# A change to a kernel

A Trainium2 kernel in raw Bass. Each change is traced through the code before it is run; then its result is given, and at the end why.

## The inputs

From the reference program:

~~~python
kernel_name = 'mk_decoder_preln_d1_seqx_r2_c53a22'
~~~

The reference program's inputs, by name, type and shape:

~~~text
x: float32 [8, 224, 512]
ctx_1024: float32 [8, 750, 512]
mask_BxS2_bk0: bool [8, 750]
L0_attn_qkv_w: float32 [768, 512]
L0_attn_qkv_alpha: float32 [768, 1]
L0_attn_bias_q: float32 [1, 16, 1, 1]
L0_attn_bias_k: float32 [1, 16, 1, 1]
L0_attn_q_alpha: float32 [1, 16, 1, 1]
L0_attn_q_zp: float32 [1, 16, 1, 1]
L0_attn_k_alpha: float32 [1, 16, 1, 1]
L0_attn_k_zp: float32 [1, 16, 1, 1]
L0_attn_v_alpha: float32 [1, 16, 1, 1]
L0_attn_v_zp: float32 [1, 16, 1, 1]
L0_attn_attn_alpha: float32 [1, 16, 1, 1]
L0_attn_attn_zp: float32 [1, 16, 1, 1]
L0_attn_proj_w: float32 [512, 256]
L0_attn_proj_b: float32 [512]
L0_attn_proj_alpha: float32 [512, 1]
L0_xattn_Wq: float32 [512, 32]
L0_xattn_bq: float32 [32]
L0_xattn_Wk: float32 [512, 32]
L0_xattn_bk: float32 [32]
L0_xattn_Wv: float32 [512, 32]
L0_xattn_bv: float32 [32]
L0_xattn_Wout: float32 [512, 512]
L0_xattn_bout: float32 [512]
L0_ffn_gamma: float32 [512]
L0_ffn_beta: float32 [512]
L0_ffn_Wr: float32 [512, 8]
L0_ffn_br: float32 [8]
L0_ffn_W1: float32 [8, 512, 2048]
L0_ffn_b1: float32 [8, 2048]
L0_ffn_W2: float32 [8, 2048, 512]
L0_ffn_b2: float32 [8, 512]
~~~

## The kernel

This version passes the check below. Parts that the changes do not touch are left out, as marked.

~~~python
from contextlib import ExitStack
import concourse.bass as bass
from concourse import mybir
F32 = mybir.dt.float32
F16 = mybir.dt.float16
BF16 = mybir.dt.bfloat16
I32 = mybir.dt.int32
U32 = mybir.dt.uint32
U8 = mybir.dt.uint8
ALU = mybir.AluOpType
ACT = mybir.ActivationFunctionType
AX = mybir.AxisListType
# ... lines 13 to 18 left out
class Uses:
# ... lines 20 to 25 left out
    def before(self, name, n):
        return n * self.per_batch[self.bank[name]] + self.nth[name]
    def upto(self, name, n):
        return n * self.per_batch[self.bank[name]] + self.nth[name] + 1
def decoder_layer(nc, A, out, scr):
    BATCH, SEQ, DIM = A["x"].shape
# ... lines 32 to 37 left out
    TILES = BATCH * 2
# ... lines 39 to 42 left out
    KC = 6
# ... lines 44 to 47 left out
    assert PT == 112 and KT == 125 and DIM == 512 and HD == 16 and XD == 32 and EXPERTS == 8
    SLOT = 128
    PICKS = 2 * BATCH * SEQ
# ... lines 51 to 53 left out
    CAP = BATCH * SLICE
    CAP_TILES = CAP // SLOT
    assert SLICE > SEQ and CAP % SLOT == 0
    FC = FF // 128
    PIECE = C4 * 128 + DIM
    RING = 4
    NSTAGE = 2
    EACH = 2
# ... lines 62 to 77 stand in the diff
        if q < ATT:
            order.append((("s", q), q % SRING))
        if 3 <= q < ATT + 3:
            order.append((("pt", q - 3), 2 + (q - 3) % 2))
        if q in (4, 12):
            order.append((("o", q // 8), 4))
        if q in (13, 21):
            order.append((("oT", q // 8 - 1), 3))
# ... lines 86 to 91 left out
    U = Uses(order)
    with ExitStack() as ctx:
        def sb(name, shape, dt):
            return ctx.enter_context(nc.sbuf_tensor(name, shape, dt))
        def sem(name):
            return ctx.enter_context(nc.semaphore(name))
        B = [ctx.enter_context(nc.psum_tensor(f"bank{i}", [128, 512], F32)) for i in range(8)]
        filled = [sem(f"filled{i}") for i in range(8)]
        drained = [sem(f"drained{i}") for i in range(8)]
# ... lines 101 to 144 left out
        mask8 = sb("mask8", [BATCH * KC, KT], U8)
        maskf = sb("maskf", [BATCH * KC, KT], F32)
        mbias = sb("mbias", [KT, BATCH * KC], F32)
# ... lines 148 to 153 left out
        class Region:
            def __init__(self, whole):
                self.whole, self.at = whole, 0
            def take(self, parts, n, dt=F32):
                words = n if dt in (F32, I32, U32) else (n + 1) // 2
                t = self.whole[0:parts, self.at:self.at + words]
                self.at += words
                assert self.at <= self.whole.shape[1], self.at
                return t if dt == F32 else t.bitcast(dt)
        lent = Region(w_exp[:, 1].rearrange("p a f n -> p (a f n)").bitcast(F32))
        ctx_in = lent.take(KT, KC * DIM).rearrange("p (k c) -> p k c", k=KC)
        ctxT = lent.take(128, C4 * CTX).rearrange("p (c k) -> p c k", c=C4)
        x_in = lent.take(PT, 2 * DIM).rearrange("p (j c) -> p j c", j=2)
        xn = lent.take(PT, 2 * DIM).rearrange("p (j c) -> p j c", j=2)
        xh = lent.take(128, C4 * SEQ, F16).rearrange("p (c t) -> p c t", c=C4)
        xl = lent.take(128, C4 * SEQ, F16).rearrange("p (c t) -> p c t", c=C4)
        kvT = lent.take(2 * XD, CTX)
        raw_at, q_at = lent.at, KC * DIM
        uq = lent.take(128, OC * SEQ).rearrange("p (o t) -> p o t", o=OC)
        Pb = lent.take(128, PRING * 2 * SEQ).rearrange("p (r h t) -> p r h t", r=PRING, h=2)
        Eb = lent.take(128, PRING * 2 * SEQ).rearrange("p (r h t) -> p r h t", r=PRING, h=2)
        x2n = lent.take(PT, 2 * DIM).rearrange("p (j c) -> p j c", j=2)
        x2T = lent.take(128, C4 * SEQ).rearrange("p (c t) -> p c t", c=C4)
        o32 = lent.take(PT, CH)
        oT = lent.take(128, CH // 128 * PT).rearrange("p (c t) -> p c t", c=CH // 128)
        work = sb("work", [128, WORK_WORDS], F32)
        own = Region(work[:, :])
# ... lines 181 to 186 left out
        late = Region(w_exp[:, 0, 0, EARLY:FC].rearrange("p f n -> p (f n)").bitcast(F32))
        E2 = late.take(128, KC * SEQ).rearrange("p (k t) -> p k t", k=KC)
        late = Region(w_exp[:, 0, 1, EARLY:FC].rearrange("p f n -> p (f n)").bitcast(F32))
# ... lines 190 to 193 left out
        qes, qos, kTs, vTs = [[tokens_last(r) for r in (own, late)] for _ in range(4)]
        vNs, vzs = [[tokens_first(r) for r in (own, late)] for _ in range(2)]
# ... lines 196 to 205 left out
        vr = own.take(PT, 2)
# ... lines 207 to 217 left out
        mx = own.take(PT, ATT * 2).rearrange("p (q h) -> p q h", h=2)
        nb = own.take(PT, ATT * 2).rearrange("p (q h) -> p q h", h=2)
        sums = own.take(PT, ATT * 2).rearrange("p (q h) -> p q h", h=2)
        ssa = own.take(PT, ATT * 2).rearrange("p (q h) -> p q h", h=2)
        ra = own.take(PT, ATT * 2).rearrange("p (q h) -> p q h", h=2)
# ... lines 223 to 231 left out
        prep = Region(lent.whole[:, raw_at:])
        qkv_raw = prep.take(128, OC * DIM).rearrange("p (t c) -> p t c", t=OC)
        wout_raw = prep.take(128, XREP * XD // 128 * DIM).rearrange("p (t c) -> p t c", t=DIM // 128)
        proj_raw = prep.take(128, DIM // 128 * CH).rearrange("p (t c) -> p t c", t=DIM // 128)
        prep2 = Region(lent.whole[:, q_at:q_at + C4 * CTX])
        qkv_int = prep2.take(128, OC * DIM, F16).rearrange("p (t c) -> p t c", t=OC)
        proj_int = prep2.take(128, DIM // 128 * CH).rearrange("p (t c) -> p t c", t=DIM // 128)
        ffn = Region(work[:, :])
        xg = ffn.take(128, 2 * DIM, F16)
        xgT = ffn.take(128, 8 * 128, F16).rearrange("p (c t) -> p c t", c=8)
        h32 = ffn.take(128, 2 * 512).rearrange("p (r n) -> p r n", r=2)
        hTh = ffn.take(128, FC * 128, F16).rearrange("p (f t) -> p f t", f=FC)
        hTl = ffn.take(128, FC * 128, F16).rearrange("p (f t) -> p f t", f=FC)
        ysb = ffn.take(128, DIM)
        more_stage = [ffn.take(128, PIECE) for _ in range(RING - NSTAGE)]
        allp = ffn.take(PT, TILES * 2 * EXPERTS).rearrange("p (t k e) -> p t k e", t=TILES, k=2)
        posy = ffn.take(PT, TILES * 2).rearrange("p (t k) -> p t k", t=TILES)
        total = ffn.take(PT, EXPERTS)
        tot_i = ffn.take(PT, EXPERTS, I32)
        tl = ffn.take(PT, EXPERTS)
        ends = [ffn.take(PT, EXPERTS) for _ in range(2)]
        base = ffn.take(PT, EXPERTS)
        shift = ffn.take(PT, EXPERTS)
        zsel = ffn.take(EXPERTS, EXPERTS)
        zsum = ffn.take(EXPERTS, 1)
        NTAB = FFN_TILES + 2
        tile_no = ffn.take(1, NTAB * EXPERTS).rearrange("p (t e) -> p t e", e=EXPERTS)
        past = ffn.take(1, NTAB * EXPERTS).rearrange("p (t e) -> p t e", e=EXPERTS)
        skip = ffn.take(1, EXPERTS)
        tile_f = ffn.take(1, NTAB)
        NOUT = 4
        fin = Region(work[:, :])
        y0 = fin.take(PT, NOUT * DIM).rearrange("p (r c) -> p r c", r=NOUT)
        y1 = fin.take(PT, NOUT * DIM).rearrange("p (r c) -> p r c", r=NOUT)
        rs = fin.take(PT, NOUT * DIM).rearrange("p (r c) -> p r c", r=NOUT)
        oo = fin.take(PT, NOUT * DIM).rearrange("p (r c) -> p r c", r=NOUT)
        crow = fin.take(2 * EXPERTS, DIM)
        coefT = stage[0:2 * EXPERTS].rearrange("p s n -> p (s n)")[:, 0:TILES * PT].rearrange("p (t n) -> p t n", t=TILES)
        coef = sb("coef", [PT, TILES, 2 * EXPERTS], F32)
        ssum = sb("ssum", [PT, TILES], F32)
        pos = sb("pos", [PT, TILES, 2], U32)
        posf = sb("posf", [PT, TILES, 2], F32)
        taken = sb("taken", [PT, EXPERTS], F32)
        first_place = sb("first_place", [PT, EXPERTS], F32)
        xg_tile = sb("xg_tile", [1, FFN_TILES + 2], I32)
        zero_at = sb("zero_at", [EXPERTS, 1], U32)
# ... lines 278 to 283 stand in the diff
        prep_p = sem("prep_p")
        ctx_loaded = sem("ctx_loaded")
        x_loaded = sem("x_loaded")
        stats = [sem(f"stats{k}") for k in range(4)]
        eps_added = [sem(f"eps_added{k}") for k in range(4)]
        rstd_ready = [sem(f"rstd_ready{k}") for k in range(4)]
        normed = [sem(f"normed{k}") for k in range(4)]
# ... lines 291 to 305 left out
        res_ready = sem("res_ready")
# ... lines 307 to 320 left out
        place_drained = sem("place_drained")
# ... lines 322 to 341 left out
        b2_loaded = sem("b2_loaded")
        coef_filled = sem("coef_filled")
        coefT_ready = sem("coefT_ready")
        res_loaded = [sem(f"res_loaded{r}") for r in range(NOUT)]
        y_gathered = [sem(f"y_gathered{r}") for r in range(NOUT)]
        c_filled = sem("c_filled")
        c_drained = sem("c_drained")
        route = sem("route")
# ... lines 350 to 356 stand in the diff
        x_rows = A["x"].rearrange("b (j p) c -> p b j c", p=PT)
        ctx_rows = A["ctx"].rearrange("b (k p) c -> p b k c", p=KT)
        res_rows = scr["res"].rearrange("(b j p) c -> p b j c", p=PT, j=2)
        res_all = scr["res"].rearrange("(t p) c -> p t c", p=PT)
        out_all = out.rearrange("(t p) c -> p t c", p=PT)
        xg_slices = scr["xg"].rearrange("(e b h p) c -> p e (b h) c", e=EXPERTS, b=BATCH, h=2)
        xg_all = scr["xg"].rearrange("(t p) c -> p t c", p=SLOT)
# ... lines 364 to 379 left out
        def wait_apart(eng, *waits):
            waits = [(s, eng.to_reg(value)) for s, value in waits]
            eng.wait_ge(loaded, LOADED)
            for s, value in waits:
                eng.wait_ge(s, value)
# ... lines 385 to 406 left out
        ]
        for i, name in enumerate(("q_alpha", "q_zp", "k_alpha", "k_zp", "v_alpha", "v_zp", "bias_q", "bias_k")):
            loads.append((headp[:, i:i + 1], A[name].rearrange("a h b c -> h (a b c)")))
        for i, name in enumerate(("attn_alpha", "attn_zp", "v_alpha", "q_alpha", "k_alpha")):
            loads.append((rowp[:, i, :], over(A[name].rearrange(by_head), PT)))
        LOADED = 16 * len(loads)
        def splits(n):
# ... lines 414 to 449 stand in the diff
                with nc.allow_non_contiguous_dma(reason="small parameter vectors"):
                    sp.dma_start(dst, src).then_inc(loaded, 16)
            def load_x(n):
                sp.dma_start(x_in.unsqueeze(1), x_rows[:, bass.ds(n, 1)]).then_inc(x_loaded, 16)
            def load_ctx(n):
                sp.dma_start(ctx_in.unsqueeze(1), ctx_rows[:, bass.ds(n, 1)]).then_inc(ctx_loaded, 16)
            def load_residual(n):
                sp.dma_start(xpb.unsqueeze(1), x_rows[:, bass.ds(n, 1)]).then_inc(xr_loaded, 16)
            def store_batch(n, b):
                sp.wait_ge(res_ready, n + 1)
                sp.dma_start(res_rows[:, bass.ds(n, 1)], x1s[b].unsqueeze(1)).then_inc(res_stored, 16)
            def load_early(i):
                for k in range(EACH):
                    sp.wait_ge(split_done, i)
                    load_piece(sp, 0, i + k, k)
            def fill_zeros(n, b):
                if not (isinstance(n, int) and n == 0):
                    sp.wait_ge(scattered, 64 * (n - 1))
# ... lines 468 to 476 stand in the diff
                    load_ctx(n + 1)
# ... lines 478 to 485 stand in the diff
                    load_residual(n + 1)
            load_x(0)
            load_ctx(0)
            load_residual(0)
            sp.wait_ge(consts, CONSTS)
            sp.dma_start(y_all[:, FEWEST_TILES:], zeros16[:, :].bitcast(F32).unsqueeze(1).to_broadcast(
# ... lines 492 to 504 stand in the diff
                sp.wait_ge(split_done, EARLY)
                if f % RING >= NSTAGE:
                    sp.wait_ge(scattered, 64 * BATCH)
                load_piece(sp, 0, f, f % RING)
            sp.wait_ge(res_stored, 16 * BATCH)
            with sp.Fori(1, EXPERTS) as e:
                with sp.Fori(0, FC // RING) as i:
# ... lines 512 to 527 left out
        def _(pool):
# ... lines 529 to 565 left out
            def rstd_of(k, n):
                wait_apart(pool, (stats[k], n + 1))
                g.tensor_scalar(ve[:, k], mv[:, k, :, 1], EPS_LN, None, ALU.add).then_inc(eps_added[k], 1)
                pool.wait_ge(eps_added[k], n + 1)
                g.tensor_tensor(rstd[:, k], ve[:, k], powm[0:PT, :], ALU.pow).then_inc(rstd_ready[k], 1)
            def split_piece(w, e, f):
                k = f % RING
                before = EARLY // NSTAGE if k < NSTAGE else 0
                i = before + e * (FC // RING) + f // RING - EARLY // RING
# ... lines 575 to 578 left out
            def project(q, n, b):
                if q == LN_AT:
                    rstd_of(0, n)
            def context(q, n, b):
                pass
            def early(q, n, b):
# ... lines 585 to 589 left out
                if q in (15, 23):
# ... lines 591 to 593 left out
                    pool.wait_ge(drained[U.bank[u]], U.upto(u, n))
                    j = q // 8 - 1
                    g.tensor_tensor(x1s[b][:, j], x1s[b][:, j], xpb[:, j], ALU.add).then_inc(x1_ready, 1)
            def late(q, n, b):
                q -= 1
                if 0 <= q < ATT:
                    if q >= PRING:
                        u = ("pt", q - PRING)
                        pool.wait_ge(filled[U.bank[u]], U.upto(u, n))
                    wait_apart(pool, (ra_ready, n * ATT + q + 1))
                    for h in range(2):
                        H = 2 * (q % 8) + h
                        last = g.tensor_scalar(Pb[0:PT, q % PRING, h], Eb[0:PT, q % PRING, h],
                                               ra[:, q, h:h + 1], zH[:, H:H + 1], ALU.mult, ALU.add)
                    last.then_inc(affine_done, 1)
            def cross(q, n, b):
                if q == 0:
# ... lines 611 to 640 stand in the diff
            for i in range(EARLY, FC):
                split_piece(w_exp[:, 0], 0, i)
            def split_expert(e, place, first):
                if not first:
                    wait_apart(pool, (y_filled, first_tile(pool, e - 1)))
                for f in range(FC):
                    split_piece(w_exp[:, place], e, f)
            split_expert(1, 1, True)
            pool.wait_ge(routed, 1)
            with pool.Fori(1, EXPERTS // 2) as m:
                for place in range(2):
                    split_expert(2 * m + place, place, False)
# ... lines 653 to 665 left out
        def _(act):
# ... lines 667 to 669 left out
            def open_(u, n):
                act.wait_ge(filled[U.bank[u]], U.upto(u, n))
                return B[U.bank[u]]
            def copy_out(u, n, dst, src):
                act.wait_ge(filled[U.bank[u]], U.upto(u, n))
                s.activation(dst, src, ACT.Copy).then_inc(drained[U.bank[u]], 1)
            def project(q, n, b):
                if q in XT_AT:
                    j = XT_AT[q]
# ... lines 679 to 681 left out
                if q in QKV_AT:
                    p = QKV_AT[q]
# ... lines 684 to 687 left out
                    last.then_inc(drained[7], 1)
                if q == VN_AT:
                    copy_out("vN", n, vNs[b], B[7][0:PT, 0:CH].bitcast(F16).rearrange("p (j c) -> p j c", j=2))
            def context(q, n, b):
                if q in CTXT_AT and CTXT_AT[q] % 2 == 0:
                    k = CTXT_AT[q]
                    copy_out(("ctxT", k), n, ctxT[:, :, k * KT:(k + 1) * KT],
                             B[6][:, 0:4 * KT].rearrange("p (c t) -> p c t", c=C4))
                if q in KV_AT:
                    h = KV_AT[q]
                    bank = open_(("kv", h), n)
                    s.activation(kvT[:, h * CTX // 2:(h + 1) * CTX // 2], bank[0:2 * XD, 0:CTX // 2], ACT.Identity,
                                 bias=bkv[:, 0:1], accum_out=ksum[:, h:h + 1]).then_inc(drained[6], 1)
                if q == KVN_AT:
                    copy_out("kvN", n, kvN[:, :, 0:2 * XD], B[6][0:KT, 0:KC * 2 * XD].rearrange("p (k d) -> p k d", k=KC))
            def early(q, n, b):
                if 4 <= q < ATT + 4 and q % 2 == 0:
                    u = ("pt", q - 4)
                    if q - 4 >= PRING:
                        act.wait_ge(av_done, n * ATT + q - 4 - PRING + 1)
                    bank = open_(u, n)
                    s.activation(ptb[:, (q - 4) % PRING].rearrange("p k h t -> p (k h t)"), bank[0:PT, 0:4 * PT],
                                 ACT.Identity, bias=nmagic[0:PT, 0:1]).then_inc(drained[U.bank[u]], 1)
                if q in (14, 22):
                    copy_out(("oT", q // 8 - 1), n, oT, B[3][:, 0:2 * PT].rearrange("p (c t) -> p c t", c=2))
            def late(q, n, b):
                if q < ATT:
                    u = ("s", q)
                    act.wait_ge(nb_ready, n * ATT + q + 1)
                    if q >= PRING:
                        act.wait_ge(affine_done, n * ATT + q - PRING + 1)
# ... lines 719 to 724 left out
                    last.then_inc(drained[U.bank[u]], 1)
            def cross(q, n, b):
                if q in SPLIT_AT and splits(n):
                    k = SPLIT_AT[q]
                    act.wait_ge(piece_loaded[k], 32 * (n + 1))
                    s.activation(w_exp[:, 0, 0, bass.ds(EACH * n + k, 1), :], stage[:, k:k + 1, :], ACT.Copy)\
                        .then_inc(high_done, 1)
                if q == 2:
                    copy_out(("x2T", 0), n, x2T[:, :, 0:PT], B[5][:, 0:4 * PT].rearrange("p (c t) -> p c t", c=C4))
                if q == 4:
                    bank = open_("q2", n)
                    s.activation(q2, bank[0:XD, 0:SEQ], ACT.Identity, bias=bq2[:, 0:1]).then_inc(drained[5], 1)
                if q == 8:
                    copy_out("qn", n, qn, B[5][0:XD, 0:SEQ])
                if 9 <= q < 12:
                    a = q - 9
                    bank = open_(("st", a), n)
                    for k in (2 * a, 2 * a + 1):
                        last = s.activation(E2[0:KT, k], bank[0:KT, k % 2 * SEQ:(k % 2 + 1) * SEQ], ACT.Exp,
                                            bias=mbias[:, bass.ds(n * KC + k, 1)])
# ... lines 745 to 757 stand in the diff
                                            accum_out=psum8[:, j:j + 1])
# ... lines 759 to 765 stand in the diff
                act.wait_ge(zero_filled[b], 16 * BATCH)
            def load_xg(i):
                at = act.value_load(xg_tile[0:1, bass.ds(i, 1)], min_val=0, max_val=EXPERTS * CAP_TILES - 1)
                act.dma_start(xg.unsqueeze(1), xg_all[:, bass.ds(at, 1)]).then_inc(xg_loaded, 16)
            load_xg(0)
            act.wait_ge(xT_filled, 1)
            load_xg(1)
# ... lines 773 to 792 left out
        def _(pe):
            t = nc.tensor
            def close(mm, u):
                mm.then_inc(filled[U.bank[u]], 1)
            def open_(u, n):
                pe.wait_ge(drained[U.bank[u]], U.before(u, n))
                return B[U.bank[u]]
# ... lines 800 to 805 left out
            t.transpose(B[1][0:KT, 0:BATCH * KC], maskf[:, :], ident[0:BATCH * KC, 0:BATCH * KC]).then_inc(prep_p, 1)
# ... lines 807 to 821 left out
            def project(q, n, b):
                if q in XT_AT:
                    j = XT_AT[q]
# ... lines 825 to 830 left out
                if q in QKV_AT:
                    p = QKV_AT[q]
# ... lines 833 to 839 left out
                if q == VN_AT:
# ... lines 841 to 847 left out
            def context(q, n, b):
                if q in CTXT_AT:
                    k = CTXT_AT[q]
# ... lines 851 to 857 left out
                if q in KV_AT:
                    h = KV_AT[q]
# ... lines 860 to 864 left out
                if q == KVN_AT:
                    wait_apart(pe, (drained[6], U.before("kvN", n)), (kvc_ready, n + 1))
# ... lines 867 to 870 left out
                if q == COV_AT:
# ... lines 872 to 875 left out
            def early(q, n, b):
                pass
            def late(q, n, b):
                if q == 0:
                    pe.wait_ge(qkv_ready, n + 1)
                if q < ATT:
# ... lines 882 to 888 left out
                if 3 <= q < ATT + 3:
                    bank = open_(("pt", q - 3), n)
                    pe.wait_ge(p_ready, n * ATT + q - 3 + 1)
                    for k in range(2):
                        for h in range(2):
                            last = t.transpose(bank[0:PT, (2 * k + h) * PT:(2 * k + h + 1) * PT],
                                               Pb[0:PT, (q - 3) % PRING, h, k * PT:(k + 1) * PT], ident[0:PT, 0:PT])
                    close(last, ("pt", q - 3))
                if 4 <= q < ATT + 4:
                    r = q - 4
                    if r == 0:
                        pe.wait_ge(drained[7], U.upto("vN", n))
# ... lines 901 to 907 stand in the diff
                        H = 2 * (r % 8) + h
                        for k in range(2):
                            last = t.matmul(B[4][0:PT, H * HD:(H + 1) * HD], ptb[:, r % PRING, k, h],
                                            vNs[b][:, k, H * HD:(H + 1) * HD], start=(H == 0 and k == 0), stop=False,
                                            skip_group_check=True)
                    last.then_inc(av_done, 1)
                    if r % 8 == 7:
# ... lines 915 to 919 left out
                if q in (13, 21):
                    j = q // 8 - 1
                    pe.wait_ge(drained[4], U.upto(("o", j), n))
# ... lines 923 to 926 left out
                if q in (14, 22):
                    j = q // 8 - 1
                    bank = open_(("pj", j), n)
                    pe.wait_ge(drained[3], U.upto(("oT", j), n))
# ... lines 931 to 933 left out
            def cross(q, n, b):
# ... lines 935 to 947 left out
                if q == 5:
                    wait_apart(pe, (drained[5], U.before("y", n)), (drained[6], U.upto("C", n)))
# ... lines 950 to 976 left out
                    close(last, "av")
                if q == 13:
                    bank = open_("hT", n)
                    for j in range(2):
                        last = t.transpose(bank[0:XD, j * PT:(j + 1) * PT], hd[:, j], ident[0:PT, 0:PT])
                    close(last, "hT")
                if q in (14, 15):
# ... lines 984 to 998 stand in the diff
                            last = t.matmul(bank[0:PT, j * EXPERTS:(j + 1) * EXPERTS], x2T[:, c, j * PT:(j + 1) * PT], wr[:, c, :],
                                            start=(c == 0), stop=(c == C4 - 1))
                    close(last, "lg")
            def place(q, n, b):
                if q == 1:
                    pe.wait_ge(batch_marked, n + 1)
# ... lines 1005 to 1011 stand in the diff
                                     start=(i == 0), stop=(i == j))
# ... lines 1013 to 1019 stand in the diff
                for c in range(8):
                    last = t.transpose(B[4][:, :].bitcast(F16)[:, c * 128:(c + 1) * 128], xg[:, c * 128:(c + 1) * 128], ident16[:, :])
                last.then_inc(xT_filled, 1)
            for i in range(8):
                pe.wait_ge(drained[i], BATCH * U.per_batch[i])
            pe.wait_ge(place_drained, BATCH)
            pe.wait_ge(routed, 1)
            transpose_xg(0)
            with pe.Fori(0, EXPERTS // 2) as m:
                for place in range(2):
                    e, w = 2 * m + place, w_exp[:, place]
# ... lines 1031 to 1063 left out
        def _(dve):
            v = nc.vector
            class Chain:
                def __init__(self, s, n, per_batch):
                    self.s, self.base, self.k = s, n * per_batch, 0
                def __call__(self, ins, plain=False):
                    self.k += 1
                    ins.then_inc(self.s, 1)
                    if plain:
                        wait_apart(dve, (self.s, self.base + self.k))
                    else:
                        dve.wait_ge(self.s, self.base + self.k)
            prep = sem("prep_chain")
            chained = [0]
            def link(ins):
                chained[0] += 1
                ins.then_inc(prep, 1)
                dve.wait_ge(prep, chained[0])
# ... lines 1082 to 1120 left out
            link(v.tensor_scalar(mbias[:, :], B[1][0:KT, 0:BATCH * KC], MASKED, None, ALU.mult))
# ... lines 1122 to 1141 left out
            def open_(u, n):
                dve.wait_ge(filled[U.bank[u]], U.upto(u, n))
                return B[U.bank[u]]
            chains = {}
            def project(q, n, b):
                if q == LN_AT:
                    chains["va"] = Chain(va, n, VA_STEPS)
                    dve.wait_ge(x_loaded, 16 * (n + 1))
                    stats_of(0, n, chains["va"], x_in)
                link = chains.get("va")
                if q == LN_AT + 1:
                    norm(0, n, xn, x_in)
                if q in XT_AT:
                    j = XT_AT[q]
                    dve.wait_ge(xh_ready, 2 * n + j + 1)
                    t = slice(j * PT, (j + 1) * PT)
                    v.tensor_tensor(xl[:, :, t], B[7][:, 0:4 * PT].rearrange("p (c t) -> p c t", c=C4), xh[:, :, t],
                                    ALU.subtract).then_inc(drained[7], 1)
                if q == CLIP_AT:
                    dve.wait_ge(drained[7], U.upto(("qkv", 2), n))
# ... lines 1162 to 1169 left out
                if q == VN_AT + 1:
                    dve.wait_ge(drained[7], U.upto("vN", n))
# ... lines 1172 to 1176 left out
                    assert link.k == VA_STEPS, link.k
            def context(q, n, b):
                if q in CTXT_AT and CTXT_AT[q] % 2 == 1:
                    k = CTXT_AT[q]
                    bank = open_(("ctxT", k), n)
                    v.tensor_copy(ctxT[:, :, k * KT:(k + 1) * KT],
                                  bank[:, 0:4 * KT].rearrange("p (c t) -> p c t", c=C4)).then_inc(drained[6], 1)
                if q == KVN_AT - 1:
                    dve.wait_ge(drained[6], U.upto(("kv", 1), n))
                    Chain(vx, n, VX_STEPS)(v.scalar_tensor_tensor(kshift, ksum[:, 0:1], ksum[:, 1:2], kneg[:, :], ALU.add, ALU.mult))
                    v.tensor_scalar(kvT, kvT, kshift[:, 0:1], None, ALU.add).then_inc(kvc_ready, 1)
                if q == COV_AT:
                    v.tensor_copy(covC, open_("C", n)[0:XD, 0:XD]).then_inc(drained[6], 1)
            def early(q, n, b):
                if q == 0:
                    chains["vb"] = Chain(vb, n, VB_STEPS)
                if 4 <= q < ATT + 4 and q % 2 == 1:
                    u = ("pt", q - 4)
                    if q - 4 >= PRING:
                        dve.wait_ge(av_done, n * ATT + q - 4 - PRING + 1)
                    bank = open_(u, n)
                    v.tensor_scalar(ptb[:, (q - 4) % PRING].rearrange("p k h t -> p (k h t)"), bank[0:PT, 0:4 * PT],
                                    -MAGIC, None, ALU.add).then_inc(drained[U.bank[u]], 1)
                if 2 <= q < ATT + 2:
                    dve.wait_ge(affine_done, n * ATT + q - 2 + 1)
                    P = Pb[0:PT, (q - 2) % PRING]
                    v.tensor_scalar(P, P, MAGIC + Q8[0], MAGIC + Q8[1], ALU.max, ALU.min).then_inc(p_ready, 1)
                if q in (12, 20):
                    bank = open_(("o", q // 8 - 1), n)
                    v.tensor_tensor(o32.rearrange("p (h d) -> p h d", d=HD),
                                    bank[0:PT, 0:CH].rearrange("p (h d) -> p h d", d=HD),
                                    oscale[:, :].unsqueeze(2).to_broadcast([PT, HEADS, HD]),
                                    ALU.mult).then_inc(drained[4], 1)
                if q in (15, 23):
# ... lines 1211 to 1214 left out
                    v.tensor_tensor(x1s[b][:, j], bank[0:PT, :], palpha[:, :], ALU.mult).then_inc(drained[2], 1)
            def late(q, n, b):
                link = chains["vb"]
                if 1 <= q < ATT + 1:
                    H = slice(2 * ((q - 1) % 8), 2 * ((q - 1) % 8) + 2)
                    u = ("s", q - 1)
                    dve.wait_ge(drained[U.bank[u]], U.upto(u, n))
                    link(v.tensor_tensor(ssa[:, q - 1], sums[:, q - 1], rowp[:, 0, H], ALU.mult))
                    v.reciprocal(ra[:, q - 1], ssa[:, q - 1]).then_inc(ra_ready, 1)
                if q < ATT:
# ... lines 1225 to 1228 left out
                if q == STEPS - 1:
                    assert link.k == VB_STEPS, link.k
            def cross(q, n, b):
                if q == 0:
                    chains["vc"] = Chain(vc, n, VC_STEPS)
                    dve.wait_ge(x1_ready, 2 * (n + 1))
                    stats_of(1, n, chains["vc"], x1s[b])
                link = chains["vc"]
                if q == 1:
                    norm(1, n, x2n, x1s[b])
                if q == 3:
                    v.tensor_copy(x2T[:, :, PT:SEQ], open_(("x2T", 1), n)[:, 0:4 * PT].rearrange("p (c t) -> p c t", c=C4))\
                        .then_inc(drained[5], 1)
                if q == 5:
                    dve.wait_ge(drained[5], U.upto("q2", n))
                    bank = open_("y", n)
                    v.tensor_tensor(zq, bank[0:XD, 0:SEQ], q2, ALU.mult)
                    v.tensor_copy(qnat, bank[0:PT, 256:256 + 2 * XD].rearrange("p (j d) -> p j d", j=2)).then_inc(drained[5], 1)
                if q == 6:
                    v.tensor_scalar(vr, open_("var", n)[0:PT, 0:2], 0.0, 1.0 / ((CTX - 1) * DIM), ALU.max, ALU.mult)\
                        .then_inc(drained[5], 1)
# ... lines 1250 to 1256 left out
                if q == 12:
                    bank = open_("av", n)[0:PT, 0:2 * (XD + 1)].rearrange("p (j d) -> p j d", j=2)
                    link(v.reciprocal(rden, bank[:, :, XD]))
                    for j in range(2):
                        last = v.tensor_scalar(hd[:, j], bank[:, j, 0:XD], rden[:, j:j + 1], None, ALU.mult)
                    last.then_inc(drained[5], 1)
                if q in (14, 15):
                    j = q - 14
                    if j == 0:
# ... lines 1266 to 1282 stand in the diff
                                                      ALU.subtract, ALU.mult)
                    last.then_inc(normed[3], 1)
                    wait_apart(dve, (normed[3], n + 1), (rstd_ready[3], n + 1))
                    for j in range(2):
# ... lines 1287 to 1305 stand in the diff
                        last = v.tensor_scalar(prob[:, j], pe8[:, j], pr8[:, j:j + 1], None, ALU.mult)
                    link(last, plain=True)
                    for j in range(2):
                        last = v.max(top8[:, j], prob[:, j])
                    link(last, plain=True)
                    for j in range(2):
                        last = v.max_index(idx8[:, j], top8[:, j], prob[:, j])
                    link(last)
                    link(v.tensor_copy(idxf, idx8[:, :, 0:2]))
                    v.tensor_copy(score[:, bass.ds(2 * n, 2), :], top8[:, :, 0:2])
                    for j in range(2):
                        for k in range(2):
                            last = v.tensor_scalar(pick[:, bass.ds(2 * n + j, 1), k, :], iota8[:, :].unsqueeze(1),
                                                   idxf[:, j, k:k + 1], None, ALU.is_equal)
                    last.then_inc(picked, 1)
                    assert link.k == VC_STEPS, link.k
            def place(q, n, b):
                if q == 0:
                    chains["vp"] = Chain(vp, n, VP_STEPS)
                    two = pick[:, bass.ds(2 * n, 2)]
                    dve.wait_ge(picked, n + 1)
                    v.tensor_tensor(marks, two[:, :, 0, :], two[:, :, 1, :], ALU.add).then_inc(batch_marked, 1)
                link = chains["vp"]
                if q == 2:
                    wait_apart(dve, (place_filled, n + 1))
                    link(v.tensor_tensor(slot, B[4][0:PT, 0:16].rearrange("p (j e) -> p j e", j=2),
                                         taken[:, :].unsqueeze(1).to_broadcast([PT, 2, EXPERTS]), ALU.add))
                    v.tensor_tensor(taken[:, :], taken[:, :], B[4][0:PT, 16:24], ALU.add).then_inc(place_drained, 1)
                if q == 3:
                    two = pick[:, bass.ds(2 * n, 2)]
                    for k in range(2):
                        last = v.tensor_tensor(prod[:, :, k], two[:, :, k, :], slot, ALU.mult)
                    link(last)
                    link(v.tensor_reduce(posf[:, bass.ds(2 * n, 2), :], prod, AX.X, ALU.add))
# ... lines 1340 to 1346 stand in the diff
                ins.then_inc(route, 1)
                if plain:
                    wait_apart(dve, (route, routing[0]))
                else:
                    dve.wait_ge(route, routing[0])
            dve.wait_ge(place_drained, BATCH)
            dve.wait_ge(placed, BATCH)
            dve.wait_ge(res_stored, 16 * BATCH)
# ... lines 1355 to 1432 left out
def kernel(**inputs):
# ... lines 1434 to 1439 left out
    for short, name in _INS.items():
        a = _np.ascontiguousarray(inputs[name])
        arrays[f"in_{short}_dram"] = a
        args[short] = nc.dram_tensor(f"in_{short}_dram", a.shape, _mybir.dt.from_np(a.dtype), kind="ExternalInput").ap()
    batch, seq, dim = args["x"].shape
    tokens = batch * seq
# ... lines 1446 to 1455 left out
    return r.results[0]["out_0_dram"].reshape(batch, seq, dim)
~~~

## The check

Each version is built for the chip and then run in the instruction-level simulator with its race detector on. The run must end, and the outputs must be finite and agree with the reference within bounds. A version can fail by a data race, a semaphore race, a deadlock, NaN or inf, wrong values, a read of memory that it has not written, or a refusal by the build. The simulator fills memory that was never written with NaN and refuses most reads of bytes that still belong to an earlier tile.

## Change 1, to the kernel above

~~~diff
--- before.py
+++ after.py
@@ -62,16 +62,18 @@
     ATT = 16
     STEPS = ATT + 8
     SRING, PRING = 2, 3
-    CTXT_AT = {0: 0, 1: 1, 4: 2, 8: 3, 10: 4, 11: 5}
-    KV_AT = {12: 0, 14: 1}
-    KVN_AT, COV_AT = 16, 18
-    LN_AT = 13
-    XT_AT = {15: 0, 16: 1}
-    QKV_AT = {17: 0, 19: 1, 20: 2}
-    CLIP_AT, VN_AT = 21, 22
-    CROSS_STEPS = 24
-    CROSS_AT = list(range(24))
-    SPLIT_AT = {9: 0, 20: 1}
+    CTXT_AT = {0: 0, 2: 1, 5: 2, 8: 3, 10: 4, 12: 5}
+    KV_AT = {16: 0, 17: 1}
+    KVN_AT, COV_AT = 19, 21
+    LN_AT = 1
+    XT_AT = {3: 0, 4: 1}
+    QKV_AT = {7: 0, 9: 1, 11: 2}
+    CLIP_AT, VN_AT = 12, 14
+    CROSS_STEPS, ROUTER_STEPS = 16, 8
+    CROSS_AT = [4, 5, 6, 7, 8, 9, 10, 11, 12, 13, 14, 15, 16, 17, 18, 19]
+    ROUTER_AT = [0, 1, 2, 3, 4, 5, 6, 7]
+    PLACE_AT = [18, 21, 21, 22, 23]
+    SPLIT_AT = {6: 0, 14: 1}
     EARLY = EACH * (BATCH - 2)
     order = []
     for q in range(STEPS):
@@ -278,6 +280,7 @@
         tile_tab = sb("tile_tab", [1, EXPERTS + 1], I32)
         b1raw = sb("b1raw", [128, 128], F32)
         b1T = sb("b1T", [128, EXPERTS * FC], F32)
+        print("left", nc.sbuf_bytes_remaining, own.at, ffn.at, fin.at, lent.at, raw_at, q_at, prep.at)
         loaded = sem("loaded")
         consts = sem("consts")
         prep_v = sem("prep_v")
@@ -350,7 +353,7 @@
         out_stored = [sem(f"out_stored{r}") for r in range(NOUT)]
         vc = sem("vc")
         vx = sem("vx")
-        VA_STEPS, VB_STEPS, VC_STEPS, VX_STEPS, VP_STEPS = 3, 2 * ATT, 11, 1, 3
+        VA_STEPS, VB_STEPS, VC_STEPS, VX_STEPS, VP_STEPS, CROSS_CHAIN = 3, 2 * ATT, 11, 1, 3, 4
         PREP_V = 5
         CONSTS = 26
         block = ctx.enter_context(nc.Block())
@@ -414,36 +417,41 @@
             return not isinstance(n, int) or n < BATCH - 2
         def first_tile(eng, e):
             return eng.value_load(tile_tab[0:1, bass.ds(e, 1)], min_val=0, max_val=FFN_TILES)
-        def pipeline(eng, early, late, context, cross, place, project):
-            def batch(n, b, cross_too=True, place_too=True, last=False):
+        def pipeline(eng, early, late, context, cross, router, place, project):
+            def along(q, n, b, cross_too=True, router_too=True):
+                for c in range(ROUTER_STEPS):
+                    if router_too and ROUTER_AT[c] == q:
+                        router(c, n - 2, b)
+                for c in range(CROSS_STEPS):
+                    if cross_too and CROSS_AT[c] == q:
+                        cross(c, n - 1, 1 - b)
+                for c in range(len(PLACE_AT)):
+                    if router_too and PLACE_AT[c] == q:
+                        place(c, n - 2, b)
+            def batch(n, b, cross_too=True, router_too=True, last=False):
                 for q in range(STEPS + 1):
                     if q < STEPS:
                         early(q, n, b)
                     if q > 0:
                         context(q - 1, n, b)
-                        for c in range(CROSS_STEPS):
-                            if cross_too and CROSS_AT[c] == q - 1:
-                                cross(c, n - 1, 1 - b)
-                        if place_too:
-                            place(q - 1, n - 2, b)
+                        along(q - 1, n, b, cross_too, router_too)
                         if not last:
                             project(q - 1, n + 1, 1 - b)
                     if q < STEPS:
                         late(q, n, b)
             for q in range(STEPS):
                 project(q, 0, 0)
-            batch(0, 0, cross_too=False, place_too=False)
-            batch(1, 1, place_too=False)
+            batch(0, 0, cross_too=False, router_too=False)
+            batch(1, 1, router_too=False)
             with eng.Fori(1, BATCH // 2 - 1) as m:
                 batch(2 * m, 0)
                 batch(2 * m + 1, 1)
             batch(BATCH - 2, 0)
             batch(BATCH - 1, 1, last=True)
-            for q in range(CROSS_STEPS):
-                place(q, BATCH - 2, 0)
-                cross(q, BATCH - 1, 1)
             for q in range(STEPS):
-                place(q, BATCH - 1, 1)
+                along(q, BATCH, 0)
+            for q in range(STEPS):
+                along(q, BATCH + 1, 1, cross_too=False)
         @block.sync
         def _(sp):
             for k, (dst, src) in enumerate(loads):
@@ -468,9 +476,11 @@
                 for h in range(2):
                     sp.dma_start(xg_slices[:, :, bass.ds(2 * n + h, 1), :].rearrange("p e u c -> p (e u) c"),
                                  zeros16[0:SLICE // 2, :].unsqueeze(1).to_broadcast([SLICE // 2, EXPERTS, 2 * DIM])).then_inc(zero_filled[b], 16)
-            def batch(n, b, more_x=True, more=True, before=True):
+            def batch(n, b, more_x=True, more=True, before=True, store=True):
                 if before and more:
                     load_early(EACH * (n - 1))
+                if store:
+                    store_batch(n - 2, b)
                 if more:
                     last = ("ctxT", KC - 1)
                     sp.wait_ge(filled[U.bank[last]], U.upto(last, n))
@@ -478,8 +488,6 @@
                 if more_x:
                     sp.wait_ge(normed[0], n + 2)
                     load_x(n + 2)
-                if before:
-                    store_batch(n - 1, 1 - b)
                 fill_zeros(n, b)
                 if more:
                     sp.wait_ge(x1_ready, 2 * (n + 1))
@@ -492,13 +500,14 @@
                 [SLOT, FFN_TILES - FEWEST_TILES, DIM])).then_inc(y_zeroed, 16)
             sp.wait_ge(normed[0], 1)
             load_x(1)
-            batch(0, 0, before=False)
-            batch(1, 1)
+            batch(0, 0, before=False, store=False)
+            batch(1, 1, store=False)
             with sp.Fori(1, BATCH // 2 - 1) as m:
                 batch(2 * m, 0)
                 batch(2 * m + 1, 1)
             batch(BATCH - 2, 0, more_x=False)
             batch(BATCH - 1, 1, more_x=False, more=False)
+            store_batch(BATCH - 2, 0)
             store_batch(BATCH - 1, 1)
             sp.wait_ge(picked, BATCH)
             for f in range(EARLY, FC):
@@ -611,30 +620,32 @@
                     rstd_of(1, n)
                 if q == 1:
                     pool.wait_ge(x1_ready, 2 * (n + 1))
+                    pool.wait_ge(res_ready, n)
                     for j in range(2):
                         last = g.tensor_tensor(x2[:, j], x1s[b][:, j], boutb[:, :], ALU.add)
                     last.then_inc(x1b_ready, 1)
                 if q == 6:
                     pool.wait_ge(drained[U.bank["var"]], U.upto("var", n))
                     g.tensor_tensor(sg, vr, powh[0:PT, :], ALU.pow).then_inc(sg_ready, 1)
-                if q == 16:
-                    rstd_of(2, n)
-                if q == 17:
-                    rstd_of(3, n)
                 if q in SPLIT_AT and splits(n):
                     k = SPLIT_AT[q]
                     f = bass.ds(EACH * n + k, 1)
                     wait_apart(pool, (high_done, EACH * n + k + 1))
                     g.tensor_tensor(w_exp[:, 0, 1, f, :], stage[:, k:k + 1, :], w_exp[:, 0, 0, f, :],
                                     ALU.subtract).then_inc(split_done, 1)
+            def router(q, n, b):
+                if q == 0:
+                    rstd_of(2, n)
+                if q == 1:
+                    rstd_of(3, n)
             def place(q, n, b):
-                if q == 5:
+                if q == 4:
                     wait_apart(pool, (placed, n + 1), (zero_filled[b], 16 * (n - b) + 32), (xs_ready, n + 1))
                     for j in range(2):
                         for k in range(2):
                             g.indirect_dma_start(scr["xg"], bass.IndirectOffsetOnAxis(ap=place_now[:, j, k:k + 1], axis=0),
                                                  xs[:, j], None).then_inc(scattered, 16)
-            pipeline(pool, early, late, context, cross, place, project)
+            pipeline(pool, early, late, context, cross, router, place, project)
             pool.wait_ge(placed, BATCH)
             g.iota(tile_no, pattern=[[1, FFN_TILES + 2], [0, EXPERTS]], base=0, channel_multiplier=0,
                    allow_small_or_imprecise_dtypes=True).then_inc(numbered, 1)
@@ -745,13 +756,14 @@
                     last.then_inc(drained[5], 1)
                 if q == 13:
                     copy_out("hT", n, hdT, B[5][0:XD, 0:SEQ])
-                if q == 19:
+            def router(q, n, b):
+                if q == 3:
                     copy_out(("x4T", 0), n, x2T[:, :, 0:PT], B[5][:, 0:4 * PT].rearrange("p (c t) -> p c t", c=C4))
                     act.wait_ge(scattered, 64 * n)
                     for j in range(2):
                         last = s.activation(xs[:, j, 0:DIM], x2n[:, j], ACT.Copy)
                     last.then_inc(xsh_ready, 1)
-                if q == 23:
+                if q == 7:
                     act.wait_ge(mlg_ready, n + 1)
                     for j in range(2):
                         last = s.activation(pe8[:, j], lg[:, j], ACT.Exp, bias=mlg[:, j:j + 1],
@@ -759,7 +771,7 @@
                     last.then_inc(pe_ready, 1)
             def place(q, n, b):
                 pass
-            pipeline(act, early, late, context, cross, place, project)
+            pipeline(act, early, late, context, cross, router, place, project)
             act.wait_ge(routed, 1)
             act.wait_ge(scattered, 64 * BATCH)
             for b in range(2):
@@ -901,7 +913,7 @@
                     if r % 8 == 0:
                         open_(("o", r // 8), n)
                     if r == 0 and not (isinstance(n, int) and n < 2):
-                        pe.wait_ge(place_drained, n - 1)
+                        pe.wait_ge(place_drained, n - 2)
                     u = ("pt", r)
                     pe.wait_ge(drained[U.bank[u]], U.upto(u, n))
                     for h in range(2):
@@ -984,15 +996,16 @@
                     j = q - 14
                     bank = open_(("wo", j), n)
                     close(t.matmul(bank[0:PT, :], hdT[:, j * PT:(j + 1) * PT], woutS[:, :], start=True, stop=True), ("wo", j))
-                if q in (19, 20):
-                    j = q - 19
+            def router(q, n, b):
+                if q in (3, 4):
+                    j = q - 3
                     if j == 0:
                         pe.wait_ge(xn4_ready, n + 1)
                     bank = open_(("x4T", j), n)
                     for c in range(C4):
                         last = t.transpose(bank[:, c * PT:(c + 1) * PT], x2n[:, j, c * 128:(c + 1) * 128], ident[0:PT, 0:PT])
                     close(last, ("x4T", j))
-                if q == 21:
+                if q == 5:
                     bank = open_("lg", n)
                     for j in range(2):
                         for c in range(C4):
@@ -1005,7 +1018,7 @@
                     if isinstance(n, int) and n >= BATCH - 2:
                         pe.wait_ge(drained[4], 2 * BATCH)
                     else:
-                        pe.wait_ge(drained[4], U.before(("o", 0), n + 2))
+                        pe.wait_ge(drained[4], U.upto(("o", 1), n + 2))
                     for j in range(2):
                         for i in range(j + 1):
                             t.matmul(B[4][0:PT, 8 * j:8 * j + 8], (tri16 if i == j else ones16)[0:PT, 0:PT], marks[:, i],
@@ -1013,7 +1026,7 @@
                     for i in range(2):
                         last = t.matmul(B[4][0:PT, 16:24], ones16[0:PT, 0:PT], marks[:, i], start=(i == 0), stop=(i == 1))
                     last.then_inc(place_filled, 1)
-            pipeline(pe, early, late, context, cross, place, project)
+            pipeline(pe, early, late, context, cross, router, place, project)
             def transpose_xg(i):
                 pe.wait_ge(xg_loaded, 16 * (i + 1))
                 pe.wait_ge(xT_ready, i)
@@ -1266,17 +1279,23 @@
                         dve.wait_ge(x1b_ready, n + 1)
                     bank = open_(("wo", j), n)
                     v.tensor_tensor(x2[:, j], bank[0:PT, :], x2[:, j], ALU.add).then_inc(drained[5], 1)
-                if q == 16:
+                if q == 15:
+                    assert link.k == CROSS_CHAIN, link.k
+            def router(q, n, b):
+                if q == 0:
+                    chains["vr"] = link = Chain(vc, n, VC_STEPS)
+                    link.k = CROSS_CHAIN
                     dve.wait_ge(drained[5], U.upto(("wo", 1), n))
                     stats_of(2, n, link, x2)
-                if q == 17:
+                link = chains["vr"]
+                if q == 1:
                     norm(2, n, x2n, x2)
                     dve.wait_ge(normed[2], n + 1)
                     stats_of(3, n, link, x2n)
                     for j in range(2):
                         last = v.tensor_tensor(x1s[b][:, j], x2[:, j], x2n[:, j], ALU.add)
                     last.then_inc(res_ready, 1)
-                if q == 18:
+                if q == 2:
                     wait_apart(dve, (stats[3], n + 1))
                     for j in range(2):
                         last = v.scalar_tensor_tensor(x2n[:, j], x2n[:, j], mv[:, 3, j, 0:1], gammab[:, :],
@@ -1287,19 +1306,19 @@
                         last = v.scalar_tensor_tensor(x2n[:, j], x2n[:, j], rstd[:, 3, j:j + 1], betab[:, :],
                                                       ALU.mult, ALU.add)
                     last.then_inc(xn4_ready, 1)
-                if q == 20:
+                if q == 4:
                     v.tensor_copy(x2T[:, :, PT:SEQ], open_(("x4T", 1), n)[:, 0:4 * PT].rearrange("p (c t) -> p c t", c=C4))\
                         .then_inc(drained[5], 1)
                     dve.wait_ge(xsh_ready, n + 1)
                     for j in range(2):
                         last = v.tensor_tensor(xs[:, j, DIM:2 * DIM], x2n[:, j], xs[:, j, 0:DIM], ALU.subtract)
                     last.then_inc(xs_ready, 1)
-                if q == 22:
+                if q == 6:
                     v.tensor_tensor(lg, open_("lg", n)[0:PT, 0:2 * EXPERTS].rearrange("p (j e) -> p j e", j=2),
                                     brb[:, :].unsqueeze(1).to_broadcast([PT, 2, EXPERTS]), ALU.add).then_inc(drained[5], 1)
                     dve.wait_ge(drained[5], U.upto("lg", n))
                     v.tensor_reduce(mlg, lg, AX.X, ALU.max, negate=True).then_inc(mlg_ready, 1)
-                if q == 23:
+                if q == 7:
                     dve.wait_ge(pe_ready, n + 1)
                     link(v.reciprocal(pr8, psum8))
                     for j in range(2):
@@ -1340,7 +1359,7 @@
                     wait_apart(dve, (scattered, 64 * n))
                     v.tensor_copy(place_now, posf[:, bass.ds(2 * n, 2), :]).then_inc(placed, 1)
                     assert link.k == VP_STEPS, link.k
-            pipeline(dve, early, late, context, cross, place, project)
+            pipeline(dve, early, late, context, cross, router, place, project)
             routing = [0]
             def link(ins, plain=False):
                 routing[0] += 1
~~~

### Trace

1. The diff, hunk by hunk.
- Schedule tables: the `CTXT_AT`, `KV_AT`, `KVN_AT`, `COV_AT`, `LN_AT`, `XT_AT`, `QKV_AT`, `CLIP_AT`, `VN_AT` and `SPLIT_AT` steps move. `CROSS_AT` becomes 4..19, and the new tables are `ROUTER_AT` (0..7) and `PLACE_AT`.
- A `print` of region totals.
- `CROSS_CHAIN = 4` is added; `VC_STEPS` stays 11.
- `pipeline`: `router(c, n - 2, b)`, `cross(c, n - 1, 1 - b)` and `place(c, n - 2, b)` all run in the body of batch n. The epilogue changes to match.
- SP: `store_batch(n - 2, b)` replaces `store_batch(n - 1, 1 - b)` and moves up (`x1s`, `res_ready`, `res_stored`).
- Pool: a wait on `res_ready`; `rstd_of(2)` and `rstd_of(3)` move to `router`; the scatter moves to place step 4.
- ACT: the x4T copy, `xs` and `pe8` move to `router`.
- PE: the `place_drained` wait becomes n - 2, the place matmul waits on `upto(("o", 1), n + 2)`, and x4T and lg move to `router` (bank 5).
- DVE: old cross steps 16 to 23 become router steps 0 to 7, with `Chain(vc, n, VC_STEPS)` started at `link.k = CROSS_CHAIN`.

2. Tables and prologue. The prologue runs `project(q, 0, 0)` alone. LN at 1, norm at 2, XT at 3 and 4, QKV at 7, 9 and 11, CLIP at 12, VN at 14 and its tail at 15 keep their relative order. Bank 6 in a body is ctxT at 0, 2, 5, 8, 10, 12, then kv at 16 and 17, kvN at 19 and C at 21, the same succession as before. Parity also holds: ACT copies even ctxT indices and DVE odd ones, whatever the step.

3. Does context(n) overwrite `kvT` while cross(n-1) still needs it? The last st copy on ACT is cross step 11, at q = 15, and it waits for `filled` of `("st", 2)`. ACT writes `kvT` at q = 16, later in its own queue. The PE st matmuls are left out, but their close is what ACT waits for. For `kvN`, the av result is read by DVE at cross step 12, q = 16, and the kvN transposes come at q = 19 on PE. The Trainium skill's TensorE page states that matmuls complete in program order, so the `filled` of kvN follows av. This closes.

4. Bank 5. In body n, PE issues x4T 0 at q = 3, x4T 1 at q = 4 and lg at q = 5, for batch n-2. The earliest bank-5 copy of cross(n-1) is x2T at cross step 2, q = 6. `open_` on x2T needs lg drained, which DVE does in router step 6, called before cross step 2 in `along(6)`. The use order matches the per-batch counts.

5. `x2n`, `x2` and `x1s`. norm(1) rewrites `x2n` in cross step 1, q = 5. At q = 4 DVE has already waited for x4T 1 filled and for `xsh_ready`, so the PE and ACT reads are done. Pool rewrites `x2` in cross step 1 after `pool.wait_ge(res_ready, n)`; for cross batch 1 that needs count 1, given by router(0) step 1. `x1s[b]` of batch n-2 is read by the store in body n and rewritten at early q = 15; the wait lines there (1211 to 1214) are left out.

6. Bank 4. Place at q = 21 waits `drained[4]` for `upto(("o", 1), n + 2)`: for place batch 0 in body 2 this is 6, met by DVE at early q = 20. In body 3, r = 0 waits `place_drained` for 3 - 2 = 1, the count from body 2. In body 2 the wait is for 0. This closes. The scatter at q = 23 makes SP's `fill_zeros(n)` wait for 64 * (n - 1); what follows it on SP, `load_residual(n + 1)`, is first needed in body n + 1. No cycle arises there.

7. The `vc` chain. `Chain.__call__` does `self.k += 1`, `ins.then_inc(self.s, 1)`, then waits for `self.base + self.k`, with base `n * per_batch`. Cross uses `Chain(vc, n, VC_STEPS)` and so does router. This is one cumulative counter, with 11 per batch, and it is correct only if all 11 increments of batch n-2 precede the first of batch n-1. Is that so under the new tables?

8. Links counted in router. Step 7 has five: reciprocal, `prob`, max, max_index and idxf. Steps 0 and 1 call `stats_of(2, ...)` and `stats_of(3, ...)`. The assertions `link.k == CROSS_CHAIN` (4) and the final `link.k == VC_STEPS` (11) leave 11 - 4 - 5 = 2 links for two `stats_of` calls. Both calls run the same function on two tokens' halves, so one link each. The body of `stats_of` is left out; the count rests on those asserts. By that count `stats_of(1, ...)` in cross step 0 also links once.

9. Trips by hand on DVE. Body 0: no cross and no router; `vc` = 0. Body 1: cross(0) only, base 0, links 1 to 4; `vc` = 4 and every wait is met. Body 2 (the first loop trip, m = 1): router(0) step 0 at q = 0 sets k = 4, then links to 5: `vc` = 5, wait 5, met. Router(0) step 1 at q = 1 links to 6: `vc` = 6, wait 6, met.

10. At q = 4 of body 2, `along` calls router(0) step 4, which has no link, then cross step 0 because `CROSS_AT[0]` is 4. It makes `chains["vc"] = Chain(vc, 1, VC_STEPS)` with base 11. It waits for `x1_ready` of 4, which batch 1 gave in body 1, and calls `stats_of(1, ...)`. Its link raises `vc` to 7 and waits for 11 + 1 = 12.

11. Who can supply the missing five? They are the five links of router(0) step 7, at `ROUTER_AT[7]` = 7, later in the same DVE stream. `vc` is incremented in the printed code only through `Chain`, and `Chain` waits on `dve`. DVE therefore stands at a wait that only its own later instructions could satisfy. Separate names, `chains["vr"]` and `chains["vc"]`, keep the Python counters apart but not the semaphore.

12. Could an unusual distribution of links avoid it? Were `stats_of` to link nothing, router would end at 4 + 5 = 9 and the build assert would fire. Cross also has the visible `link(v.reciprocal(rden, ...))`, but that comes at q = 16, after router step 7; the early step-0 link is the fatal one. In the former schedule all of cross ran in one body before the next cross began, so the count was serial.

13. Remaining places. The `print` names all exist at that line; `nc.sbuf_bytes_remaining` is unknown builder behaviour and decides nothing. The chains `vp`, `va` and `vb` are each used by one batch at a time: `vp` runs 18 to 22 in a body, and `va` runs 1 to 15. The split waits on `high_done` and `piece_loaded[k]` keep index n - 1.

14. Weighing. Storage and bank orders close wherever lines are printed. The certain fault is the shared `vc` counter: in body 2, DVE waits for 12 with the counter at 7, on every schedule. ACT, PE, Pool and SP then stall behind DVE. No race appears in the printed lines before that point, so the forecast is a hang.

Verdict before the run: it deadlocks (chance of passing: 3 in 100).

### Result

The version deadlocked.

~~~text
DeadlockException: Deadlock detected!
simulate(): machine quiescent with 17 timeline(s) still parked — deadlock:
  Core 0: DVE waits for an instruction of its own.
  The program has branches, so an instruction said to be still to come may never run.
  Core 0: DVE is stuck at I-8563 (BNStatsAggregate, kernel.py:1147): vc (Sem211) is 7 and must be >= 12. DVE I-8405 (BNStats, kernel.py:1144) adds 1 on each pass of its loop, and DVE is stuck in that loop at I-8563; 61 more instructions would add to it.
  Core 0: ACT is stuck at 
~~~

## Trying a fix

Steps 10 and 11 found it: `vc` is 7 and must be >= 12 at `stats_of(1, ...)` of cross batch 1, short of router batch 0's last five links. The two interleaved chains need separate semaphores and per-batch counts of 4 and 7. The message is cut at ACT.

~~~diff
--- before.py
+++ after.py
@@ -353,6 +353,7 @@
         out_stored = [sem(f"out_stored{r}") for r in range(NOUT)]
         vc = sem("vc")
+        router_chain = sem("router_chain")
         vx = sem("vx")
-        VA_STEPS, VB_STEPS, VC_STEPS, VX_STEPS, VP_STEPS, CROSS_CHAIN = 3, 2 * ATT, 11, 1, 3, 4
+        VA_STEPS, VB_STEPS, VC_STEPS, VX_STEPS, VP_STEPS, ROUTER_CHAIN = 3, 2 * ATT, 4, 1, 3, 7
         PREP_V = 5
         CONSTS = 26
@@ -1281,9 +1282,8 @@
                     v.tensor_tensor(x2[:, j], bank[0:PT, :], x2[:, j], ALU.add).then_inc(drained[5], 1)
                 if q == 15:
-                    assert link.k == CROSS_CHAIN, link.k
+                    assert link.k == VC_STEPS, link.k
             def router(q, n, b):
                 if q == 0:
-                    chains["vr"] = link = Chain(vc, n, VC_STEPS)
-                    link.k = CROSS_CHAIN
+                    chains["vr"] = link = Chain(router_chain, n, ROUTER_CHAIN)
                     dve.wait_ge(drained[5], U.upto(("wo", 1), n))
                     stats_of(2, n, link, x2)
@@ -1338,5 +1338,5 @@
                                                    idxf[:, j, k:k + 1], None, ALU.is_equal)
                     last.then_inc(picked, 1)
-                    assert link.k == VC_STEPS, link.k
+                    assert link.k == ROUTER_CHAIN, link.k
             def place(q, n, b):
                 if q == 0:
~~~

Each semaphore now carries one serial chain: cross makes 4 links and router 7 per batch, so every wait counts only earlier DVE increments. One more semaphore is used, likely within the 256 on the core, of which some are reserved. The printed orders on banks 4 and 5, `x2`, `x2n` and the scatter close. The remaining risk is a left-out line, such as a wait around `x1s` or a shared statistics tile, with a race that the hang hid. Chance of passing: 80 in 100.

The patched version passed the check.

The pass confirms that the separate counts cure the deadlock and that the waits around `x1s` in left-out lines, like any sharing of statistics tiles, fail nothing in the simulator; it was not run on a chip. No order is added, and the overlap of router and cross stays; the price is one more semaphore. Separate semaphores are one cure and not a need, as the try has it: one semaphore would also serve if the value of each wait followed the new order of the links. The printed lines show no second place to mend: `va`, `vb` and `vp` each serve one batch at a time.

## Why change 1 failed

The rule comes from the code's arithmetic: a cumulative count serves as one engine's chain only if the bases follow the order in which that engine issues the links. Before the change, all 24 cross steps of a batch ran before the next cross, so a base of 11 per batch agreed with that order. A chip would hang too (not run): the Trainium skill's page on debugging hangs lists an unsatisfiable set of semaphore waits as a cause of a hang, and here the wait cannot be met.

The trace in hindsight. The forecast was right. Steps 7 to 11 decided it, and they hold. Step 8 inferred one link per `stats_of` from the asserts, since its body is left out; the build and pass of the patched version, with its assert on 7 router links, bear out the totals of 4 and 7. Step 5 left the rewrite of `x1s` open, its waits not printed; the deadlock did not settle it, but the patched version keeps those lines and passes. Step 14's stall of PE, Pool and SP is likely; the printed message names only DVE and ACT.

To carry over. When a stage is split so that two batches interleave on one engine, check each cumulative semaphore they share: write its increments in the new program order and compare every wait's base plus index with the running count.
